# A change to a kernel

A Trainium2 kernel in Tile for eight cores. Each change is traced through the code before it is run; then its result is given, and at the end why.

## The inputs

From the reference program:

~~~python
kernel_name = 'mk_xattn_ffn_d1_seqx_r4_3b9cda'
~~~

The reference program's inputs, by name, type and shape, before any split over the cores:

~~~text
x: bfloat16 [8, 256, 512]
ctx_2048: bfloat16 [8, 256, 512]
mask_Bx1x2048_fk1: bfloat16 [8, 1, 512]
L0_xattn_Wq: bfloat16 [256, 256]
L0_xattn_bq: bfloat16 [256]
L0_xattn_Wk: bfloat16 [256, 256]
L0_xattn_bk: bfloat16 [256]
L0_xattn_Wv: bfloat16 [256, 256]
L0_xattn_bv: bfloat16 [256]
L0_ffn_router_w: bfloat16 [8, 512]
L0_ffn_shared_gate: bfloat16 [352, 512]
L0_ffn_shared_up: bfloat16 [352, 512]
L0_ffn_shared_down: bfloat16 [512, 352]
L0_ffn_w_gate: bfloat16 [8, 352, 512]
L0_ffn_w_up: bfloat16 [8, 352, 512]
L0_ffn_w_down: bfloat16 [8, 512, 352]
~~~

## The kernel

This version passes the check below.

~~~python
from contextlib import ExitStack
import concourse.bass as bass
import concourse.tile as tile
from concourse import mybir
from concourse.kernels.custom_comms.operand import get_peer_info
from concourse.libnrt import PhysicalAddress
from concourse.replica_groups import logical_to_physical_core_id
AF = mybir.ActivationFunctionType
ALU = mybir.AluOpType
F32 = mybir.dt.float32
BF = mybir.dt.bfloat16
ENG = mybir.EngineType
IF_ENG = (ENG.PE, ENG.Activation, ENG.DVE, ENG.Pool)
P = 128
C = 256
T = 512
H = 16
D = 16
E = 8
I = 352
CH = (0, 128, 224)
KC = (P, 96, P)
CAP = 64
def input_shard_spec():
    ax = ("core_a", "core_b", "hbm")
    return {
        "x": (ax, None, None),
        "ctx_2048": (ax, None, None),
        "mask_Bx1x2048_fk1": (ax, None, None),
    }
def kernel(tc, ins, outs):
    nc = tc.nc
    x = ins["x"][0]
    ctx = ins["ctx_2048"][0]
    mask = ins["mask_Bx1x2048_fk1"][0]
    out = outs[0]
    with ExitStack() as st:
        cst = st.enter_context(tc.sbuf_pool(name="cst", bufs=1))
        wp = st.enter_context(tc.sbuf_pool(name="wp", bufs=1))
        act = st.enter_context(tc.sbuf_pool(name="act", bufs=1))
        wk = st.enter_context(tc.sbuf_pool(name="wk", bufs=2))
        pw = st.enter_context(tc.sbuf_pool(name="pw", bufs=3))
        ps_s = st.enter_context(tc.psum_pool(name="ps_s", bufs=5))
        ps_o = st.enter_context(tc.psum_pool(name="ps_o", bufs=1))
        ps_m = st.enter_context(tc.psum_pool(name="ps_m", bufs=2))
        x_sb = act.tile([P, 2, T], BF, name="x_sb")
        c_sb = act.tile([P, 2, T], BF, name="c_sb")
        rows = cst.tile([1, 3 * C + T], BF, name="rows")
        par = cst.tile([1, 2, P], BF, name="par")
        colf = cst.tile([P, 10], F32, name="colf")
        bqp = cst.tile([P, 1], F32, name="bqp")
        okt = cst.tile([P, 86], F32, name="okt")
        okm = cst.tile([P, 1], BF, name="okm")
        bad = cst.tile([1, 1], mybir.dt.int32, name="bad")
        ones = cst.tile([P, P], BF, name="ones")
        rw_sb = cst.tile([E, T], BF, name="rw_sb")
        mhalf = cst.tile([P, 2], F32, name="mhalf")
        wT = {n: wp.tile([P, 2, C], BF, name="wT" + n) for n in "kqv"}
        qp = act.tile([P, 4, T], BF, name="qp")
        kp = act.tile([P, 2, T], BF, name="kp")
        va = act.tile([P, 4, H, 32], BF, name="va")
        qin = act.tile([P, 2, T], BF, name="qin")
        xin = act.tile([P, 4, 2, P], BF, name="xin")
        rw9 = cst.tile([P, 4, 9], BF, name="rw9")
        nsrw = cst.tile([P, E], F32, name="nsrw")
        warm = cst.tile([P, T], BF, name="warm")
        bvr = rows[:, 2 * C:3 * C]
        mrow = rows[:, 3 * C:3 * C + T]
        mTf = colf[:, 4:8]
        on2 = act.tile([P, 2, 4, 2, P], BF, name="on2")
        res = act.tile([P, 2, T], F32, name="res")
        osb = act.tile([P, 2, T], BF, name="osb")
        every = [act.tile([P, 7, T // n], BF, name=f"every{i}") for i, n in enumerate((1, 2, 2))]
        wg = [wp.tile([P, 4, 2 * I], BF, name=f"wg{p}") for p in range(4)] + [wp.tile([P, 4, I], BF, name="wg4")]
        wu = [wp.tile([P, 4, 2 * I], BF, name=f"wu{p}") for p in range(4)] + [wp.tile([P, 4, I], BF, name="wu4")]
        wd = [wp.tile([P, 3, 2 * T], BF, name=f"wd{p}") for p in range(4)] + [wp.tile([P, 3, T], BF, name="wd4")]
        def load_w(p):
            if p == 4:
                sg, su, sd = ins["L0_ffn_shared_gate"], ins["L0_ffn_shared_up"], ins["L0_ffn_shared_down"]
            else:
                sg, su = (ins[n][2 * p:2 * p + 2].rearrange("e i h -> (e i) h") for n in ("L0_ffn_w_gate", "L0_ffn_w_up"))
                sd = ins["L0_ffn_w_down"][2 * p:2 * p + 2].rearrange("e h i -> (e h) i")
            nc.sync.dma_start_transpose(out=wg[p][:], in_=sg[:, :])
            nc.sync.dma_start_transpose(out=wu[p][:], in_=su[:, :])
            nc.sync.dma_start_transpose(out=wd[p][:, 0:2, :], in_=sd[:, 0:256])
            nc.sync.dma_start_transpose(out=wd[p][:, 2:3, :], in_=sd[:, 224:352])
        st.enter_context(tc.manual_schedule(engines={ENG.PE, ENG.Pool, ENG.SP, ENG.DVE, ENG.Activation}))
        nc.sync.dma_start(out=x_sb[:], in_=x.rearrange("(k p) t -> p k t", p=P))
        nc.scalar.dma_start(out=c_sb[:], in_=ctx.rearrange("(k p) t -> p k t", p=P))
        for n in "kqv":
            nc.sync.dma_start_transpose(out=wT[n][:], in_=ins["L0_xattn_W" + n][:, :])
        nc.scalar.dma_start(out=rw_sb[:], in_=ins["L0_ffn_router_w"][:, :])
        for p in (4, 0, 1, 2, 3):
            load_w(p)
        ident = cst.tile([P, P], BF, name="ident")
        triu = cst.tile([P, P], BF, name="triu")
        iot = cst.tile([P, E, CAP], BF, name="iot")
        nc.vector.memset(warm[:], 0.0)
        nc.vector.memset(ones[:], 1.0)
        nc.vector.memset(mhalf[:], -0.5)
        nc.vector.memset(rw9[:, :, 8:9], 1.0 / T)
        nc.vector.memset(par[:], 0.0)
        nc.vector.memset(okt[:], 1.0)
        nc.vector.memset(va[:], 0.0)
        for q in range(2):
            nc.vector.memset(par[:, q, :].rearrange("p (j q d) -> p j q d", q=2, d=D)[:, :, q, :], 1.0)
        nc.gpsimd.dma_start(out=rows[:, 0:C], in_=ins["L0_xattn_bk"].rearrange("(o c) -> o c", o=1))
        nc.gpsimd.dma_start(out=rows[:, C:2 * C], in_=ins["L0_xattn_bq"].rearrange("(o c) -> o c", o=1))
        nc.gpsimd.dma_start(out=mrow, in_=mask[:, :])
        nc.gpsimd.dma_start(out=bvr, in_=ins["L0_xattn_bv"].rearrange("(o c) -> o c", o=1))
        nc.gpsimd.memset(ident[:], 1.0)
        nc.gpsimd.affine_select(out=ident[:], in_=ident[:], pattern=[[-1, P]], base=0,
                                channel_multiplier=1, compare_op=ALU.is_equal, fill=0.0)
        s6 = wk.tile([P, 2, 6], F32, name="s6a")
        mva = wk.tile([P, 2, 2], F32, name="mva")
        rsa = wk.tile([P, 2], F32, name="rsa")
        for k in range(2):
            nc.vector.bn_stats(out=s6[:, k, :], in_=x_sb[:, k, :])
        for k in range(2):
            nc.vector.bn_aggr(out=mva[:, k, :], in_=s6[:, k, :])
        nc.vector.tensor_scalar(out=rsa[:].unsqueeze(2), in0=mva[:, :, 1:2], scalar1=1e-5, scalar2=None, op0=ALU.add)
        nc.gpsimd.tensor_tensor(out=rsa[:], in0=rsa[:], in1=mhalf[:], op=ALU.pow)
        nc.gpsimd.memset(triu[:], 1.0)
        nc.gpsimd.affine_select(out=triu[:], in_=triu[:], pattern=[[1, P]], base=0,
                                channel_multiplier=-1, compare_op=ALU.is_ge, fill=0.0)
        nc.gpsimd.iota(iot[:], pattern=[[0, E], [1, CAP]], base=1, channel_multiplier=0,
                       allow_small_or_imprecise_dtypes=True)
        for ev in every:
            nc.gpsimd.memset(ev[:], 0.0)
        PRO, ATT, TAIL = range(3)
        phase = [PRO, 0]
        def mt(shape, dt):
            phase[1] += 1
            if phase[0] == ATT or phase[0] == TAIL and phase[1] % 7 >= 5:
                return ps_m.tile(shape, dt, name="m")
            return ps_s.tile(shape, dt, name="s")
        def evac(dst, src, n):
            if phase[0] == TAIL and n % 2 == 0:
                nc.scalar.copy(out=dst, in_=src)
            else:
                nc.vector.tensor_copy(dst, src)
        def dummy(n, w=T):
            pt = mt([P, T], F32)
            for _ in range(n):
                nc.tensor.matmul(pt[:, 0:w], lhsT=warm[:, 0:P], rhs=warm[:, 0:w], start=True, stop=True)
        def cols():
            pt = mt([P, T], F32)
            srcs = [rows[:, n * P:(n + 1) * P] for n in range(4)] + [mrow[:, n * P:(n + 1) * P] for n in range(4)] + [par[:, q, :] for q in range(2)]
            for n, r in enumerate(srcs):
                nc.tensor.matmul(pt[:, n:n + 1], lhsT=r, rhs=ones[0:1, 0:1], start=True, stop=True)
            nc.vector.tensor_copy(colf[:], pt[:, 0:10])
            nc.vector.tensor_tensor(out=bqp[:], in0=colf[:, 2:3], in1=colf[:, 8:9], op=ALU.mult)
            nc.vector.tensor_tensor(out=okt[:, 80:84], in0=mTf, in1=mTf, op=ALU.mult)
            nc.vector.tensor_tensor(out=okt[:, 80:84], in0=okt[:, 80:84], in1=mTf, op=ALU.is_equal)
        def xtrans():
            pt = mt([P, 4, 2, P], BF)
            for m in range(2):
                for t4 in range(4):
                    nc.tensor.transpose(pt[:, t4, m, :], x_sb[:, m, t4 * P:(t4 + 1) * P], ident[:])
            nc.scalar.copy(out=xin[:], in_=pt[:])
        def proj(n, src, f):
            pt = mt([P, T], F32)
            for k in range(2):
                nc.tensor.matmul(pt[:], lhsT=wT[n][:, k, f * P:(f + 1) * P], rhs=src[:, k, :], start=(k == 0), stop=(k == 1))
            return pt
        def projk(f):
            pt = proj("k", c_sb, f)
            nc.vector.tensor_scalar(out=kp[:, f, :], in0=pt[:], scalar1=colf[:, f:f + 1], scalar2=None, op0=ALU.add)
        def projq(f):
            pt = proj("q", qin, f)
            for q in range(2):
                if f == 0 and q == 0:
                    nc.scalar.activation(out=qp[:, 0, :], in_=pt[:], func=AF.Identity, scale=colf[:, 8:9], bias=bqp[:])
                else:
                    nc.vector.tensor_scalar(out=qp[:, 2 * f + q, :], in0=pt[:], scalar1=colf[:, 2 + f:3 + f],
                                            scalar2=colf[:, 8 + q:9 + q], op0=ALU.add, op1=ALU.mult)
        def vproj(sc):
            pt = mt([P, T], F32)
            for k in range(2):
                nc.tensor.matmul(pt[:, 0:C], lhsT=c_sb[:, k, sc * P:(sc + 1) * P], rhs=wT["v"][:, k, :],
                                 start=(k == 0), stop=False)
            nc.tensor.matmul(pt[:, 0:C], lhsT=ones[0:1, :], rhs=bvr, start=False, stop=True)
            nc.vector.tensor_scalar(out=va[:, sc, :, 0:16], in0=pt[:, 0:C].rearrange("p (h d) -> p h d", d=D),
                                    scalar1=mTf[:, sc:sc + 1], scalar2=None, op0=ALU.mult)
            nc.vector.tensor_copy(va[:, sc, :, 16:17], mTf[:, sc:sc + 1].unsqueeze(2).to_broadcast([P, H, 1]))
        def rwprep():
            rps = mt([P, 4, E], BF)
            for k in range(4):
                nc.tensor.transpose(rps[:, k, :], rw_sb[:, k * P:(k + 1) * P], ident[0:E, 0:E])
            nc.vector.tensor_copy(rw9[:, :, 0:E], rps[:])
        def rwsum():
            pt = mt([P, T], F32)
            for k in range(4):
                nc.tensor.matmul(pt[:, 0:E], lhsT=ones[:], rhs=rw9[:, k, 0:E], start=(k == 0), stop=(k == 3))
            nc.vector.tensor_scalar(out=nsrw[:], in0=pt[:, 0:E], scalar1=-1.0, scalar2=None, op0=ALU.mult)
        pes, ots = {}, {}
        ahead = []
        def busy(n):
            if not ahead:
                ahead.append(ps_s.tile([P, T], F32, name="s"))
            for _ in range(n):
                nc.tensor.matmul(ahead[0][:], lhsT=warm[:, 0:P], rhs=warm[:], start=True, stop=True)
        def scores(i):
            g, sc = divmod(i, 4)
            pe = pes[i] = pw.tile([P, 4, T], BF, name="pe")
            for j in range(4):
                sps = ahead.pop() if ahead else ps_s.tile([P, T], F32, name="s")
                nc.tensor.matmul(sps[:], lhsT=kp[32 * j:32 * j + 32, g // 2, sc * P:(sc + 1) * P],
                                 rhs=qp[32 * j:32 * j + 32, g, :], start=True, stop=True)
                nc.scalar.activation(out=pe[:, j, :], in_=sps[:], func=AF.Exp, scale=0.25)
        def av(i):
            g, sc = divmod(i, 4)
            f, q = divmod(g, 2)
            if sc == 0:
                ots[g] = ps_o.tile([P, 4, 4, 32], F32, name="o")
            ot, pe = ots[g], pes.pop(i)
            for j in range(4):
                for t4 in range(4):
                    nc.tensor.matmul(ot[:, t4, j, :], lhsT=pe[:, j, t4 * P:(t4 + 1) * P], rhs=va[:, sc, 8 * f + 2 * j + q, :],
                                     start=(sc == 0 and j == 0 and t4 == 0), stop=(sc == 3 and j == 3 and t4 == 3),
                                     skip_group_check=True)
            if sc == 3:
                rc = wk.tile([P, 4, 4, 1], F32, name="rc")
                of = wk.tile([P, 4, 4, D], F32, name="of")
                ok4 = okt[:, 16 * g:16 * g + 16].rearrange("p (k j o) -> p k j o", k=4, j=4)
                nc.vector.reciprocal(rc[:], ot[:, :, :, 16:17])
                nc.vector.tensor_tensor(out=rc[:], in0=rc[:], in1=mTf.unsqueeze(2).unsqueeze(3).to_broadcast([P, 4, 4, 1]), op=ALU.mult)
                nc.vector.tensor_tensor(out=of[:], in0=ot[:, :, :, 0:16], in1=rc[:].to_broadcast([P, 4, 4, D]), op=ALU.mult)
                nc.vector.tensor_scalar(out=ok4, in0=ot[:, :, :, 16:17], scalar1=1e-15, scalar2=None, op0=ALU.is_gt)
                nc.vector.scalar_tensor_tensor(out=ok4, in0=ot[:, :, :, 16:17], scalar=1e20, in1=ok4, op0=ALU.is_lt, op1=ALU.mult)
                hi, lo = (on2[:, n, :, f, :].rearrange("p k (j q d) -> p k j q d", q=2, d=D)[:, :, :, q, :] for n in range(2))
                nc.vector.tensor_copy(hi, of[:])
                nc.vector.tensor_tensor(out=lo, in0=of[:], in1=hi, op=ALU.subtract)
        def ffn_tile(m):
            lgs = wk.tile([P, 9], F32, name="lgs")
            lgm = wk.tile([P, E], F32, name="lgm")
            mx = wk.tile([P, 8], F32, name="mx")
            nm = wk.tile([P, 1], F32, name="nm")
            msk = wk.tile([P, E], BF, name="msk")
            pr = wk.tile([P, E], F32, name="pr")
            sm = wk.tile([P, 1], F32, name="sm")
            cbh = wk.tile([P, E], BF, name="cbh")
            posm = wk.tile([P, E], BF, name="posm")
            s6 = wk.tile([P, 6], F32, name="s6")
            mv = wk.tile([P, 2], F32, name="mv")
            rs = wk.tile([P, 1], F32, name="rs")
            rs1 = wk.tile([P, 1], F32, name="rs1")
            nmr = wk.tile([P, 1], F32, name="nmr")
            xb = wk.tile([P, T], BF, name="xb")
            xT = wk.tile([P, 4, P], BF, name="xT")
            oh = wk.tile([P, E, CAP], BF, name="oh")
            ohc = wk.tile([P, E, CAP], BF, name="ohc")
            ohT = wk.tile([P, 4, P], BF, name="ohT")
            xg = wk.tile([P, 4, E * CAP], BF, name="xg")
            ths = wk.tile([P, 3, P], F32, name="ths")
            hs = wk.tile([P, 3, P], BF, name="hs")
            ysb = wk.tile([P, 4, T], BF, name="ysb")
            st8 = {}
            def A():
                xa = st8["xa"] = mt([P, T], F32)
                lg = mt([P, T], F32)
                nc.tensor.matmul(xa[:], lhsT=ident[:], rhs=x_sb[:, m, :], start=True, stop=False, skip_group_check=True)
                for n in range(2):
                    for t4 in range(4):
                        nc.tensor.matmul(xa[:, t4 * P:(t4 + 1) * P], lhsT=on2[:, n, t4, m, :], rhs=ident[:], start=False,
                                         stop=(n == 1), skip_group_check=True)
                for n in range(3):
                    for t4 in range(4):
                        lhsT = xin[:, t4, m, :] if n == 0 else on2[:, n - 1, t4, m, :]
                        nc.tensor.matmul(lg[:, 0:9], lhsT=lhsT, rhs=rw9[:, t4, :], start=(n == 0 and t4 == 0), stop=(n == 2 and t4 == 3))
                nc.vector.bn_stats(out=s6[:], in_=xa[:])
                nc.vector.tensor_copy(lgs[:], lg[:, 0:9])
                nc.vector.bn_aggr(out=mv[:], in_=s6[:])
                nc.vector.scalar_tensor_tensor(out=lgm[:], in0=nsrw[:], scalar=lgs[:, 8:9], in1=lgs[:, 0:E], op0=ALU.mult, op1=ALU.add)
                nc.vector.tensor_scalar(out=rs[:], in0=mv[:, 1:2], scalar1=1e-5, scalar2=None, op0=ALU.add)
                nc.gpsimd.tensor_tensor(out=rs[:], in0=rs[:], in1=mhalf[:, 0:1], op=ALU.pow)
                nc.vector.max(out=mx[:], in_=lgm[:])
                nc.vector.tensor_scalar(out=msk[:], in0=lgm[:], scalar1=mx[:, 1:2], scalar2=None, op0=ALU.is_ge)
            def B():
                xa = st8["xa"]
                pp = mt([P, T], F32)
                nc.tensor.matmul(pp[:, 0:E], lhsT=triu[:], rhs=msk[:], start=True, stop=True)
                nc.vector.tensor_tensor(out=posm[:], in0=pp[:, 0:E], in1=msk[:], op=ALU.mult)
                nc.vector.tensor_tensor(out=oh[:], in0=iot[:], in1=posm[:].unsqueeze(2).to_broadcast([P, E, CAP]), op=ALU.is_equal)
                nc.vector.tensor_scalar(out=xb[:], in0=xa[:], scalar1=mv[:, 0:1], scalar2=rs[:], op0=ALU.subtract, op1=ALU.mult)
                nc.vector.tensor_scalar(out=rs1[:], in0=rs[:], scalar1=1.0, scalar2=None, op0=ALU.add)
                nc.vector.scalar_tensor_tensor(out=nmr[:], in0=mv[:, 0:1], scalar=-1.0, in1=rs[:], op0=ALU.mult, op1=ALU.mult)
                nc.vector.scalar_tensor_tensor(out=nm[:], in0=mx[:, 0:1], scalar=-1.0, in1=rs[:], op0=ALU.mult, op1=ALU.mult)
                if m:
                    nc.scalar.activation(out=res[:, m, :], in_=xa[:], func=AF.Identity, scale=rs1[:], bias=nmr[:])
                else:
                    nc.vector.tensor_scalar(out=res[:, m, :], in0=xa[:], scalar1=rs1[:], scalar2=nmr[:], op0=ALU.mult, op1=ALU.add)
            def C():
                xtp = mt([P, 4, P], BF)
                for t4 in range(4):
                    nc.tensor.transpose(xtp[:, t4, :], xb[:, t4 * P:(t4 + 1) * P], ident[:])
                evac(xT[:], xtp[:], 0)
            def G(n):
                for k in (2 * n, 2 * n + 1):
                    gx = mt([P, T], F32)
                    nc.tensor.matmul(gx[:], lhsT=xb[:, k * P:(k + 1) * P], rhs=oh[:].rearrange("p e c -> p (e c)"), start=True, stop=True)
                    evac(xg[:, k, :], gx[:], k + 1)
            def W():
                nc.vector.tensor_scalar(out=okt[:, 64 + 8 * m:72 + 8 * m], in0=posm[:], scalar1=float(CAP), scalar2=None, op0=ALU.is_le)
                nc.vector.reduce_sum(out=okt[:, 84 + m:85 + m], in_=msk[:], axis=mybir.AxisListType.X)
                nc.vector.tensor_scalar(out=okt[:, 84 + m:85 + m], in0=okt[:, 84 + m:85 + m], scalar1=2.0, scalar2=None, op0=ALU.is_equal)
                nc.scalar.activation(out=pr[:], in_=lgm[:], func=AF.Exp, bias=nm[:], scale=rs[:], accum_out=sm[:])
                nc.vector.reciprocal(sm[:], sm[:])
                nc.vector.scalar_tensor_tensor(out=cbh[:], in0=pr[:], scalar=sm[:], in1=msk[:], op0=ALU.mult, op1=ALU.mult)
                nc.vector.tensor_tensor(out=ohc[:], in0=oh[:], in1=cbh[:].unsqueeze(2).to_broadcast([P, E, CAP]), op=ALU.mult)
            def shared(w):
                dst = mt([P, 3, P], F32)
                for j in range(3):
                    for k in range(4):
                        nc.tensor.matmul(dst[:, j, :], lhsT=w[:, k, CH[j]:CH[j] + P], rhs=xT[:, k, :], start=(k == 0), stop=(k == 3))
                return dst
            def S1():
                gs = shared(wg[4])
                nc.scalar.activation(out=ths[:], in_=gs[:], func=AF.Tanh, scale=0.5)
            def S2():
                us = shared(wu[4])
                nc.vector.scalar_tensor_tensor(out=hs[:], in0=ths[:], scalar=1.0, in1=us[:], op0=ALU.add, op1=ALU.mult)
            def ex(e):
                p, h = divmod(e, 2)
                if h == 0:
                    st8[p] = wk.tile([P, 2, 3, CAP], BF, name="he")
                gu = mt([P, 2, 3, CAP], F32)
                for w_i, w in enumerate((wg[p], wu[p])):
                    for j in range(3):
                        for k in range(4):
                            nc.tensor.matmul(gu[:, w_i, j, :], lhsT=w[:, k, h * I + CH[j]:h * I + CH[j] + P],
                                             rhs=xg[:, k, e * CAP:(e + 1) * CAP], start=(k == 0), stop=(k == 3))
                th = wk.tile([P, 3, CAP], F32, name="th")
                nc.scalar.activation(out=th[:], in_=gu[:, 0], func=AF.Tanh, scale=0.5)
                nc.vector.scalar_tensor_tensor(out=st8[p][:, h], in0=th[:], scalar=1.0, in1=gu[:, 1], op0=ALU.add, op1=ALU.mult)
            def O():
                otp = mt([P, 4, P], BF)
                for p4 in range(4):
                    nc.tensor.transpose(otp[:, p4, :], ohc[:, 2 * p4:2 * p4 + 2, :].rearrange("p e c -> p (e c)"), ident[:])
                nc.vector.tensor_copy(ohT[:], otp[:])
            def dn(p):
                yp = mt([P, T], F32)
                for j in range(3):
                    for h in range(2):
                        nc.tensor.matmul(yp[h * 64:h * 64 + 64, :], lhsT=st8[p][0:KC[j], h, j, :],
                                         rhs=wd[p][0:KC[j], j, h * T:(h + 1) * T], start=(j == 0), stop=(j == 2))
                evac(ysb[:, p, :], yp[:], p + 1)
            def Z(c, n):
                acc = mt([P, T // n], F32)
                sl = slice(c * T // n, (c + 1) * T // n)
                for p in (0, 1, 2, 4, 3):
                    if p < 4:
                        nc.tensor.matmul(acc[:], lhsT=ohT[:, p, :], rhs=ysb[:, p, sl], start=(p == 0), stop=(p == 3))
                        continue
                    for j in range(3):
                        nc.tensor.matmul(acc[:], lhsT=hs[0:KC[j], j, :], rhs=wd[4][0:KC[j], j, sl], start=False, stop=False)
                nc.vector.scalar_tensor_tensor(out=osb[:, m, sl], in0=acc[:], scalar=0.5, in1=res[:, m, sl], op0=ALU.mult, op1=ALU.add)
            def general():
                A()
                B()
                C()
                S1()
                S2()
                rank = wk.tile([P, E], F32, name="rank")
                cmp = wk.tile([P, E], F32, name="cmp")
                yac = wk.tile([P, T], F32, name="yac")
                nc.vector.memset(rank[:], 0.0)
                for e in range(E):
                    nc.vector.tensor_scalar(out=cmp[:], in0=lgm[:], scalar1=lgm[:, e:e + 1], scalar2=None, op0=ALU.is_lt)
                    nc.vector.tensor_tensor(out=rank[:], in0=rank[:], in1=cmp[:], op=ALU.add)
                    if e < E - 1:
                        nc.vector.tensor_scalar(out=cmp[:, e + 1:E], in0=lgm[:, e + 1:E], scalar1=lgm[:, e:e + 1], scalar2=None, op0=ALU.is_equal)
                        nc.vector.tensor_tensor(out=rank[:, e + 1:E], in0=rank[:, e + 1:E], in1=cmp[:, e + 1:E], op=ALU.add)
                nc.vector.tensor_scalar(out=msk[:], in0=rank[:], scalar1=1.5, scalar2=None, op0=ALU.is_lt)
                nc.scalar.activation(out=pr[:], in_=lgm[:], func=AF.Exp, bias=nm[:], scale=rs[:], accum_out=sm[:])
                nc.vector.reciprocal(sm[:], sm[:])
                nc.vector.scalar_tensor_tensor(out=cbh[:], in0=pr[:], scalar=sm[:], in1=msk[:], op0=ALU.mult, op1=ALU.mult)
                nc.vector.tensor_copy(cmp[:], cbh[:])
                for e in range(E):
                    p, h = divmod(e, 2)
                    gd = mt([P, 3, P], F32)
                    ud = mt([P, 3, P], F32)
                    for dst, w in ((gd, wg[p]), (ud, wu[p])):
                        for j in range(3):
                            for k in range(4):
                                nc.tensor.matmul(dst[:, j, :], lhsT=w[:, k, h * I + CH[j]:h * I + CH[j] + P], rhs=xT[:, k, :],
                                                 start=(k == 0), stop=(k == 3))
                    td = wk.tile([P, 3, P], F32, name="td")
                    hd = wk.tile([P, 3, P], BF, name="hd")
                    nc.scalar.activation(out=td[:], in_=gd[:], func=AF.Tanh, scale=0.5)
                    nc.vector.scalar_tensor_tensor(out=hd[:], in0=td[:], scalar=1.0, in1=ud[:], op0=ALU.add, op1=ALU.mult)
                    yd = mt([P, T], F32)
                    for j in range(3):
                        nc.tensor.matmul(yd[:], lhsT=hd[0:KC[j], j, :], rhs=wd[p][0:KC[j], j, h * T:(h + 1) * T], start=(j == 0), stop=(j == 2))
                    if e:
                        nc.vector.scalar_tensor_tensor(out=yac[:], in0=yd[:], scalar=cmp[:, e:e + 1], in1=yac[:], op0=ALU.mult, op1=ALU.add)
                    else:
                        nc.vector.tensor_scalar(out=yac[:], in0=yd[:], scalar1=cmp[:, e:e + 1], scalar2=None, op0=ALU.mult)
                ysh = mt([P, T], F32)
                for j in range(3):
                    nc.tensor.matmul(ysh[:], lhsT=hs[0:KC[j], j, :], rhs=wd[4][0:KC[j], j, :], start=(j == 0), stop=(j == 2))
                nc.vector.tensor_tensor(out=yac[:], in0=yac[:], in1=ysh[:], op=ALU.add)
                for sl in (slice(0, T // 2), slice(T // 2, T)):
                    nc.vector.scalar_tensor_tensor(out=osb[:, m, sl], in0=yac[:, sl], scalar=0.5, in1=res[:, m, sl], op0=ALU.mult, op1=ALU.add)
            table = dict(general=general, A=A, B=B, C=C, G0=lambda: G(0), G1=lambda: G(1), W=W, S1=S1, S2=S2, O=O, Z=lambda: Z(0, 1), Za=lambda: Z(0, 2), Zb=lambda: Z(1, 2))
            for e in range(E):
                table[f"e{e}"] = lambda e=e: ex(e)
            for p in range(4):
                table[f"d{p}"] = lambda p=p: dn(p)
            return table
        def send(cc, first, *parts):
            for arm in tc.SwitchCoreId([ENG.Pool], n=128):
                rank = arm.logical % 8
                chip = [PhysicalAddress.from_phys(logical_to_physical_core_id(arm.logical - rank + r)) for r in range(8)]
                if rank == 0:
                    cc.wait_entry_barrier(synchronizes=[])
                for n, (m, sl) in enumerate(parts, first):
                    if rank:
                        to = get_peer_info(arm.pa, chip[0])
                        cc.remote_dma(every[n][:, rank - 1, :], osb[:, m, sl], remote_sem=cc.sems[n], pid=chip[0].pnc,
                                      routing_id=chip[0].rid, dma_engine_mask=to.peer_dma_mask)
                    else:
                        masks = [get_peer_info(c, arm.pa).peer_dma_mask for c in chip[1:]]
                        cc.wait_inc(cc.sems[n], sum(k.bit_count() for k in masks), acquire=[every[n][:]])
            for n, (m, sl) in enumerate(parts, first):
                nc.scalar.dma_start(out=out[0, m * P:(m + 1) * P, sl], in_=osb[:, m, sl])
                nc.sync.dma_start(out=out[1:8, m * P:(m + 1) * P, sl].rearrange("r p f -> p r f"), in_=every[n][:])
        tiles = ffn_tile(0), ffn_tile(1)
        def okmin():
            nc.vector.tensor_reduce(out=okm[:], in_=okt[:], op=ALU.min, axis=mybir.AxisListType.X)
        def safe():
            pt = mt([P, T], F32)
            nc.tensor.matmul(pt[0:1, 0:1], lhsT=okm[:], rhs=ones[:, 0:1], start=True, stop=True)
            nc.vector.tensor_scalar(out=bad[:], in0=pt[0:1, 0:1], scalar1=-1.0, scalar2=float(P), op0=ALU.mult, op1=ALU.add)
        def attention_general():
            vs = pw.tile([P, 4, T], BF, name="pe")
            for sc in range(4):
                pt = mt([P, T], F32)
                for k in range(2):
                    nc.tensor.matmul(pt[:, 0:C], lhsT=c_sb[:, k, sc * P:(sc + 1) * P], rhs=wT["v"][:, k, :], start=(k == 0), stop=False)
                nc.tensor.matmul(pt[:, 0:C], lhsT=ones[0:1, :], rhs=bvr, start=False, stop=True)
                nc.vector.tensor_copy(vs[:, sc, 0:C], pt[:, 0:C])
            big = pw.tile([P, 4, T], BF, name="pe")
            smb, mk, nb = (t[:] for t in (wk.tile([P, T], F32, name=f"gm{n}") for n in range(3)))
            pt = mt([P, T], F32)
            nc.tensor.matmul(pt[:], lhsT=ones[0:1, :], rhs=mrow, start=True, stop=True)
            nc.vector.tensor_copy(smb, pt[:])
            for t4 in range(4):
                nc.vector.tensor_scalar(out=mk, in0=smb, scalar1=mTf[:, t4:t4 + 1], scalar2=None, op0=ALU.mult)
                nc.vector.tensor_scalar(out=nb, in0=mk, scalar1=1.0, scalar2=1e6, op0=ALU.subtract, op1=ALU.mult)
                for h in range(H):
                    f, j, q = h // 8, h % 8 // 2, h % 2
                    dot = wk.tile([P, T], F32, name="dot")
                    gmx = wk.tile([P, 1], F32, name="gmx")
                    gsm = wk.tile([P, 1], F32, name="gsm")
                    gof = wk.tile([P, D], F32, name="gof")
                    pt = mt([P, T], F32)
                    nc.tensor.matmul(pt[:], lhsT=qp[32 * j:32 * j + 32, 2 * f + q, t4 * P:(t4 + 1) * P], rhs=kp[32 * j:32 * j + 32, f, :],
                                     start=True, stop=True)
                    nc.vector.scalar_tensor_tensor(out=dot[:], in0=pt[:], scalar=0.25, in1=mk, op0=ALU.mult, op1=ALU.mult)
                    nc.vector.tensor_tensor(out=dot[:], in0=dot[:], in1=nb, op=ALU.add)
                    nc.vector.reduce_max(out=gmx[:], in_=dot[:], axis=mybir.AxisListType.X)
                    nc.vector.tensor_scalar(out=gmx[:], in0=gmx[:], scalar1=-1.0, scalar2=None, op0=ALU.mult)
                    nc.scalar.activation(out=dot[:], in_=dot[:], func=AF.Exp, bias=gmx[:], accum_out=gsm[:])
                    nc.vector.tensor_tensor(out=big[:, 0, :], in0=dot[:], in1=mk, op=ALU.mult)
                    pT = mt([P, 4, P], BF)
                    for sc in range(4):
                        nc.tensor.transpose(pT[:, sc, :], big[:, 0, sc * P:(sc + 1) * P], ident[:])
                    nc.vector.tensor_copy(big[:, 1, :], pT[:].rearrange("p k t -> p (k t)"))
                    po = mt([P, T], F32)
                    for sc in range(4):
                        nc.tensor.matmul(po[:, 0:D], lhsT=big[:, 1, sc * P:(sc + 1) * P], rhs=vs[:, sc, D * h:D * h + D],
                                         start=(sc == 0), stop=(sc == 3))
                    nc.vector.reciprocal(gsm[:], gsm[:])
                    nc.vector.tensor_scalar(out=gof[:], in0=po[:, 0:D], scalar1=gsm[:], scalar2=None, op0=ALU.mult)
                    hi, lo = (on2[:, n, t4, f, 32 * j + 16 * q:32 * j + 16 * q + D] for n in range(2))
                    nc.vector.tensor_copy(hi, gof[:])
                    nc.vector.tensor_tensor(out=lo, in0=gof[:], in1=hi, op=ALU.subtract)
        def count():
            n_bad.append(nc.values_load(bad[0:1, 0:1], engines=IF_ENG, min_val=0, max_val=P))
        n_bad = []
        def run(names):
            for name in names.split():
                {"okmin": okmin, "safe": safe, "count": count}.get(name, lambda: tiles[int(name[-1])][name[:-2]]())()
        dummy(8)
        cols()
        xtrans()
        for k in range(2):
            nc.vector.tensor_scalar(out=qin[:, k, :], in0=x_sb[:, k, :], scalar1=mva[:, k, 0:1], scalar2=rsa[:, k:k + 1],
                                    op0=ALU.subtract, op1=ALU.mult)
        projk(0)
        projq(0)
        scores(0)
        phase[0] = ATT
        vproj(0)
        def w(n):
            return lambda: busy(n)
        def fns(*names):
            return [lambda n=n: run(n) for n in names]
        pre = {0: [lambda: vproj(1)], 1: [lambda: vproj(2)], 2: [lambda: vproj(3)], 3: [w(1), rwsum], 4: [lambda: projk(1)],
               5: [lambda: projq(1)], 6: [w(1)], 7: [w(2)], 9: fns("B.0"), 10: [w(1)], 11: fns("G1.0"), 12: [w(1)],
               13: fns("O.0"), 14: fns("e2.0"), 15: fns("d0.0", "e3.0")}
        post = {0: [w(1)], 1: [w(1)], 2: [rwprep, w(1)], 3: [w(1)], 4: [w(1)], 5: [w(1)], 6: [w(1)], 8: fns("A.0"), 9: [w(2)],
                10: fns("G0.0"), 11: fns("C.0", "W.0"), 12: fns("e0.0"), 13: fns("e1.0")}
        for i in range(16):
            if i < 15:
                scores(i + 1)
            for fn in pre.get(i, ()):
                fn()
            av(i)
            for fn in post.get(i, ()):
                fn()
        phase[0] = TAIL
        run("S1.0 d1.0 A.1 S2.0 e4.0 e5.0 e6.0 B.1 d2.0 e7.0 G0.1 G1.1 C.1 d3.0 W.1 S1.1 okmin e0.1 e1.1 safe Z.0 O.1 count e2.1 d0.1 e3.1")
        with tc.If(n_bad[0] == 0, preferred_fallthrough_block=True) as fast:
            run("e4.1 d1.1 e5.1 e6.1 d2.1 e7.1 S2.1 d3.1 Za.1 Zb.1")
        with fast.Else():
            attention_general()
            run("general.0 general.1")
        with tc.collective(replica_groups=[list(range(8))], shared_outs=[e[:] for e in every], sems=3) as cc:
            send(cc, 0, (0, slice(0, T)))
            send(cc, 1, (1, slice(0, T // 2)), (1, slice(T // 2, T)))
~~~

## The check

Each version is built for the chip and then run in the instruction-level simulator with its race detector on. The run must end, and the outputs must be finite and agree with the reference within bounds. A version can fail by a data race, a semaphore race, a deadlock, NaN or inf, wrong values, a read of memory that it has not written, or a refusal by the build. The simulator fills memory that was never written with NaN and refuses most reads of bytes that still belong to an earlier tile. Tile gives a tile its slot at its first write; tiles of one tag take their slots in the order in which the code first writes them, while other ready work may be reordered; a deadlock over slots is found when the kernel is built.

## Change 1, to the kernel above

~~~diff
--- before.py
+++ after.py
@@ -20,7 +20,8 @@
 I = 352
 CH = (0, 128, 224)
 KC = (P, 96, P)
-CAP = 64
+CAP = 56
+PAD = 64
 def input_shard_spec():
     ax = ("core_a", "core_b", "hbm")
     return {
@@ -125,8 +126,10 @@
                                 channel_multiplier=-1, compare_op=ALU.is_ge, fill=0.0)
         nc.gpsimd.iota(iot[:], pattern=[[0, E], [1, CAP]], base=1, channel_multiplier=0,
                        allow_small_or_imprecise_dtypes=True)
-        for ev in every:
-            nc.gpsimd.memset(ev[:], 0.0)
+        ohcs = [act.tile([P, E, PAD], BF, name=f"ohc{m}") for m in range(2)]
+        hes = [act.tile([P, 2, 3, PAD], BF, name=f"he{p}") for p in range(4)]
+        for t in every + ohcs + hes:
+            nc.gpsimd.memset(t[:], 0.0)
         PRO, ATT, TAIL = range(3)
         phase = [PRO, 0]
         def mt(shape, dt):
@@ -249,7 +252,7 @@
             xb = wk.tile([P, T], BF, name="xb")
             xT = wk.tile([P, 4, P], BF, name="xT")
             oh = wk.tile([P, E, CAP], BF, name="oh")
-            ohc = wk.tile([P, E, CAP], BF, name="ohc")
+            ohc = ohcs[m]
             ohT = wk.tile([P, 4, P], BF, name="ohT")
             xg = wk.tile([P, 4, E * CAP], BF, name="xg")
             ths = wk.tile([P, 3, P], F32, name="ths")
@@ -307,7 +310,7 @@
                 nc.scalar.activation(out=pr[:], in_=lgm[:], func=AF.Exp, bias=nm[:], scale=rs[:], accum_out=sm[:])
                 nc.vector.reciprocal(sm[:], sm[:])
                 nc.vector.scalar_tensor_tensor(out=cbh[:], in0=pr[:], scalar=sm[:], in1=msk[:], op0=ALU.mult, op1=ALU.mult)
-                nc.vector.tensor_tensor(out=ohc[:], in0=oh[:], in1=cbh[:].unsqueeze(2).to_broadcast([P, E, CAP]), op=ALU.mult)
+                nc.vector.tensor_tensor(out=ohc[:, :, 0:CAP], in0=oh[:], in1=cbh[:].unsqueeze(2).to_broadcast([P, E, CAP]), op=ALU.mult)
             def shared(w):
                 dst = mt([P, 3, P], F32)
                 for j in range(3):
@@ -323,7 +326,7 @@
             def ex(e):
                 p, h = divmod(e, 2)
                 if h == 0:
-                    st8[p] = wk.tile([P, 2, 3, CAP], BF, name="he")
+                    st8[p] = hes[p]
                 gu = mt([P, 2, 3, CAP], F32)
                 for w_i, w in enumerate((wg[p], wu[p])):
                     for j in range(3):
@@ -332,7 +335,7 @@
                                              rhs=xg[:, k, e * CAP:(e + 1) * CAP], start=(k == 0), stop=(k == 3))
                 th = wk.tile([P, 3, CAP], F32, name="th")
                 nc.scalar.activation(out=th[:], in_=gu[:, 0], func=AF.Tanh, scale=0.5)
-                nc.vector.scalar_tensor_tensor(out=st8[p][:, h], in0=th[:], scalar=1.0, in1=gu[:, 1], op0=ALU.add, op1=ALU.mult)
+                nc.vector.scalar_tensor_tensor(out=st8[p][:, h, :, 0:CAP], in0=th[:], scalar=1.0, in1=gu[:, 1], op0=ALU.add, op1=ALU.mult)
             def O():
                 otp = mt([P, 4, P], BF)
                 for p4 in range(4):
~~~

### Trace

1. The diff, hunk by hunk.
 - Constants: `CAP` goes from 64 to 56, and `PAD = 64` is new. `iot`, `oh`, `xg`, `gu`, `th`, the `ex` slices and the `is_le` guard in `W` move with it.
 - After the iota: `ohcs` (two [P, 8, 64] BF tiles) and `hes` (four [P, 2, 3, 64] BF tiles) come from pool `act`, and Pool zeroes them along with `every`.
 - `ohc` in `ffn_tile` becomes `ohcs[m]` and leaves the wk tag "ohc".
 - `W` writes `ohc[:, :, 0:CAP]`.
 - `ex` takes `hes[p]` in place of the wk tag "he".
 - `ex` writes `st8[p][:, h, :, 0:CAP]`.

2. Who writes the pad columns? `for t in every + ohcs + hes: nc.gpsimd.memset(t[:], 0.0)` covers all 64 columns of each block before `W` or `ex` is issued. The targets are SBUF, which Pool may write. `W` then overwrites columns 0..55 of each expert and `ex` overwrites columns 0..55 of each j. Columns 56..63 stay 0.0. Tile tracks the write-after-write on each tile, so the memset precedes the vector write. This closes.

3. Does `dn` still get legal operands? It uses `lhsT=st8[p][0:KC[j], h, j, :]`, which is 64 columns, into `yp[h * 64:h * 64 + 64, :]`, which is 64 partitions. With h = 0 rows 0..63 are written, with h = 1 rows 64..127. Rows 56..63 and 120..127 become zero rows. The counts agree: 64 stationary columns for 64 output partitions, and 512 moving columns for 512 output columns. This closes.

4. Does `O` agree with that layout? `ohc[:, 2 * p4:2 * p4 + 2, :]` is [P, 2, 64], so the rearrange gives 128 columns and `otp[:, p4, :]` is [128, 128]. Expert 2p4+1 begins at row 64, which matches the h = 1 half of `yp`. In `Z`, `ohT` rows 56..63 are zero against zero `ysb` rows. This closes.

5. `ex` at e = 0: `gu = mt([P, 2, 3, CAP], F32)` is 2·3·56 = 336 fp32, or 1344 bytes, inside one 2 KiB bank. `gu[:, w_i, j, :]` is 56 columns and `rhs=xg[:, k, 0:56]` is 56. At e = 4 the slice is 224:280, and at e = 7 it is 392:448, the end of `xg`'s 448 columns. `th` is [P, 3, 56], `gu[:, 1]` is [P, 3, 56] and the output slice `[:, h, :, 0:56]` is [P, 3, 56]. All of these agree.

6. `W`: `ohc[:, :, 0:CAP]` is [P, 8, 56], `oh` is [P, 8, 56] and the broadcast is [P, 8, 56]. `B` compares `iot` [P, 8, 56] with `posm` broadcast to the same shape. Both agree. The guard `scalar1=float(CAP)` sends a tile whose expert holds more than 56 tokens to the general arm. That arm does not use `xg`, `ohc` or `hes`, so a smaller capacity is still guarded.

7. Are the shared `hes[p]` safe between the two tiles? `d0.0` reads `hes[0]` and `e0.1` writes it later in program order, so Tile records a write-after-read dependency. `hes[3]` is read by `d3.0` before `e6.1` is issued. No slot rotation is involved, because each tile is single and lives in `act`. This closes.

8. Space per partition: "he" goes from 2·768 to 4·768, which is +1536 bytes, and "ohc" stays at 2·1024. Savings before any slot padding are 2·512 for `xg`, 2·128 for `oh`, 128 for `iot` and 2·96 for `th`, or 1600 bytes. Net growth is about nil, so this closes.

9. The remaining user of `oh` and `xg` is `G`, which no hunk touches:
 `gx = mt([P, T], F32)`
 `nc.tensor.matmul(gx[:], lhsT=xb[:, k * P:(k + 1) * P], rhs=oh[:].rearrange("p e c -> p (e c)"), start=True, stop=True)`
 `evac(xg[:, k, :], gx[:], k + 1)`
 Question: do the widths still agree? With `CAP = 64`, E·CAP = 512 = T, so `gx[:]` at 512 columns matched. With `CAP = 56`, the moving operand is 8·56 = 448 columns while the output `gx[:]` is 512. For k = 0 the instruction therefore names 448 moving columns and 512 output columns. A matmul computes `lhsT.T @ rhs`, as the Trainium skill's TensorE page states, so outside DoubleRow the output must have as many columns as `rhs`. Here it does not.

10. The same mismatch follows in `evac`. `xg` is `wk.tile([P, 4, E * CAP], ...)`, so `xg[:, k, :]` is [128, 448], while `gx[:]` is [128, 512]. For `G0.0`, with phase ATT, k + 1 is 1 or 2 and the copy is `nc.vector.tensor_copy(dst, src)` either way. Its operands have 448 and 512 elements per partition. The Trainium skill's page on DVE scalar operands says a program that writes fewer or more elements than its dst pattern promises hangs, so such a copy is not a legal elementwise instruction either. k = 1, 2 and 3 repeat both mismatches.

11. When is this met? `post[10]` holds `fns("G0.0")`, which is called in the straight-line attention loop at i = 10 while instructions are being created. `G1.0` at i = 11 and `G0.1`, `G1.1` in the tail repeat it. No data and no schedule decides it. Could the mismatch be accepted, leaving 64 columns of `gx` unwritten? The copy would still have unequal operands, so a refusal at the matmul or the copy is the consistent outcome.

12. Weighing: the padding of `ohc` and `he` is consistent and zeroed, and space, slots and guard hold. The gather in `G` keeps the width T for what is now 448 columns. That fault is certain and comes while the kernel is being built, before any run. The forecast is a refusal by the build on operand shapes.

Verdict before the run: the build refuses it (chance of passing: 3 in 100).

### Result

The version was refused by the build.

~~~text
AssertionError: matmul output free dimension mismatch: expected 448 (rhs free dimension), but got 512
~~~

## Trying a fix

Step 9 found this fault. The message's 448 is the width of `rhs` in `G`, E·CAP = 8·56, and 512 is the width of `gx`, T. A repair can give `gx` E·CAP columns; doing so at its allocation also cures step 10's copy.

~~~diff
--- before.py
+++ after.py
@@ -301,5 +301,5 @@
             def G(n):
                 for k in (2 * n, 2 * n + 1):
-                    gx = mt([P, T], F32)
+                    gx = mt([P, E * CAP], F32)
                     nc.tensor.matmul(gx[:], lhsT=xb[:, k * P:(k + 1) * P], rhs=oh[:].rearrange("p e c -> p (e c)"), start=True, stop=True)
                     evac(xg[:, k, :], gx[:], k + 1)
~~~

With `gx` at [128, 448], the matmul output matches its 448 moving columns and `evac` copies 448 elements into 448. The tile takes 1792 bytes, inside one PSUM bank, and the tag is already shared by tiles of other shapes, as in `Z`. The order of `mt` calls stays the same. Remaining risks are a space total padded otherwise than step 8 reckoned, or an expert over 56 tokens, which the guard sends to the general arm. Both look small. Chance of passing: 91 in 100.

The patched version passed the check.

The run confirms that a `gx` of E·CAP columns builds, and that the whole version, pads and shared `hes` included, passes on this input; no hunk was tested alone, and the patched version was not run on a chip. The patch cures the fault for the check and gives up no part of the change and no overlap. The slice `gx[:, 0:E * CAP]` in both the matmul and the `evac` would mend it too.

## Why change 1 failed

A matmul computes `lhsT.T @ rhs`, as the Trainium skill's TensorE page states, so outside DoubleRow its output must have exactly the free size of `rhs`. The build compares the two shapes when the instruction is created.

Before the change, `CAP = 64` made E·CAP happen to equal `T`, so a `gx` sized by `T` fitted the matmul and the copy alike.

`G` is first called by `fns("G0.0")` in `post[10]`, likely the call that raised.

On a chip. The build refuses this version, so no program exists and nothing reaches a chip.

The trace in hindsight. The forecast was right, by the right cause: step 9 decided it, and step 11 placed it rightly in the building of the kernel.

Step 10 foresaw unequal operands in `evac` as well. The build stopped at the matmul, so how it treats that copy was not seen; the patched version has equal operands there. The step leaned on the write-count rule, which concerns a program that writes fewer or more elements than the dst pattern promises; the plain shapes already showed the fault.

The patched version, which differs from the failing one only in the allocation of `gx`, passed with the rest of the change in place: zeroed pads, the 64-column operands of `dn` and the 128-column ones of `O`, reuse of `hes`, and space. That is consistent with steps 2 to 8 together and proves none alone. The printed result does not show which arm of the `tc.If` ran, so the claim of step 6 about experts over 56 tokens rests on reading the code. The sums in step 8 recount: 1024 + 256 + 128 + 192 = 1600 bytes saved against 1536 added.

To carry over. When a constant such as `CAP` changes, check every buffer sized by another constant that only happened to equal a product of it, as `T` equalled `E * CAP`, and recount both sides of each matmul and copy there, including in functions the diff leaves untouched.
